# A change to a kernel

A Trainium2 kernel in raw Bass. Each change is traced through the code before it is run; then its result is given, and at the end why.

## The inputs

From the reference program:

~~~python
kernel_name = 'mk_cond_seq_d2_seqx_r4_4ecc62'
~~~

The reference program's inputs, by name, type and shape:

~~~text
x: float32 [16, 256, 256]
cond_1024: float32 [16, 256]
mask_BxS_bf1: bool [16, 256]
L0_cond_w_proj: float32 [512, 256]
L0_cond_b_proj: float32 [512]
L0_cond_rms_weight: float32 [256]
L1_cond_wq: float32 [256, 256]
L1_cond_bq: float32 [256]
L1_cond_wk: float32 [256, 256]
L1_cond_bk: float32 [256]
L1_cond_wv: float32 [256, 256]
L1_cond_bv: float32 [256]
L1_cond_wo: float32 [256, 256]
L1_cond_bo: float32 [256]
L1_cond_ln1_g: float32 [256]
L1_cond_ln1_b: float32 [256]
L1_cond_ada1_w: float32 [256, 512]
L1_cond_ada1_b: float32 [512]
L1_cond_ln2_g: float32 [256]
L1_cond_ln2_b: float32 [256]
L1_cond_ada2_w: float32 [256, 512]
L1_cond_ada2_b: float32 [512]
L1_cond_ff_w1: float32 [256, 1024]
L1_cond_ff_b1: float32 [1024]
L1_cond_ff_w2: float32 [1024, 256]
L1_cond_ff_b2: float32 [256]
~~~

## The kernel

This version passes the check below. Parts that the changes do not touch are left out, as marked.

~~~python
from contextlib import ExitStack
import numpy as np
import concourse.bass as bass
from concourse import mybir
F32 = mybir.dt.float32
F32R = mybir.dt.float32r
U8 = mybir.dt.uint8
ACT = mybir.ActivationFunctionType
ALU = mybir.AluOpType
AX = mybir.AxisListType
P = 128
NB, SEQ, D = 16, 256, 256
NH, HD = 16, 16
FF = 1024
NT = SEQ // P
KD = D // P
MF = FF // P
PAIRS = NH // 2
QUADS = NH // 4
STK = 64
VW = 32
EPS_RMS, EPS_LN, EPS_Q = 1e-6, 1e-5, 1e-5
ROUND = 1.5 * 2.0 ** 23
MASKED = 1e30
V_G, V_B, V_ADA, V_BV, V_F1, V_SPLIT, V_SEL = 0, 4, 8, 16, 18, 26, 27
V_ONE = V_SEL + NB
V_N = V_ONE + 1
B_O = 2 * D
AHEAD = 2
SETUP_COND = 10
SETUP_WSUM = SETUP_COND + 1
SETUP_WQ = SETUP_WSUM + 2 * KD + 2 + 5 * KD
SETUP_COL = SETUP_WQ + 2
SETUP_AFF = SETUP_COL + 4
SETUP_EMB = SETUP_AFF + 2
SETUP_ALL = SETUP_EMB + 1 + 4
PE_CT, PE_SUM, PE_ADA, PE_EMB, PE_BIAS = 1, 2, 3, 4, 5
def build(nc, x_in, cond, cond_t, mask, wproj_t, rows48, vecs, bias_row, rope, ident_in,
          wqkv_in, wo_in, ada1_in, ada2_in, w1_in, w2_in, out):
    with ExitStack() as ctx:
        def sb(name, shape, dt=F32):
            return ctx.enter_context(nc.sbuf_tensor(name, shape, dt))
        def pb(name, shape):
            return ctx.enter_context(nc.psum_tensor(name, shape, F32))
        def sem(name):
            return ctx.enter_context(nc.semaphore(name))
        X = sb("X", [P, NB * NT, D])
# ... lines 48 to 104 left out
        mixed = nc.dram_tensor("mixed", (2, QUADS, P, SEQ), F32, kind="Internal").ap()
        stacked = nc.dram_tensor("stacked", (2, 2, 3, 2, P, SEQ), F32, kind="Internal").ap()
        mrows = nc.dram_tensor("mrows", (NB + 1, SEQ), F32, kind="Internal").ap()
        rsums = nc.dram_tensor("rsums", (2, NH, SEQ), F32, kind="Internal").ap()
# ... lines 109 to 134 left out
        po = pb("po", [P, 2 * SEQ])
        mb = [pb(f"mb{i}", [P, 512]) for i in range(3)]
        ld = {k: sem("ld_" + k) for k in ("wp", "c16", "ident", "ada", "small", "wqkv", "wo", "w2", "w1")}
        x_loaded = [sem("x_loaded0"), sem("x_loaded1")]
# ... lines 139 to 152 left out
        stk_in = [[sem(f"stk_in{par}{u}") for u in range(2)] for par in range(2)]
        s1_done, maxed, mt_done, mrow_ready = (sem(n) for n in ("s1_done", "maxed", "mt_done", "mrow_ready"))
        max_in = [sem("max_in0"), sem("max_in1")]
        s2_done, exped, pv_done, ot_ready = (sem(n) for n in ("s2_done", "exped", "pv_done", "ot_ready"))
        v_done, v_ready, vmask_ready = sem("v_done"), sem("v_ready"), sem("vmask_ready")
        mix_put = [sem("mix_put0"), sem("mix_put1")]
        mix_in = sem("mix_in")
        sums_in, rsum_ready, rsum_put, rsum_in = (sem(n) for n in ("sums_in", "rsum_ready", "rsum_put", "rsum_in"))
        on_f, on_hi, ont_ready = (sem(n) for n in ("on_f", "on_hi", "ont_ready"))
        wo_done, x2_ready = sem("wo_done"), sem("x2_ready")
        bn2_s, mv2_ready, rstd2_s, rstd2_ready, xh2_ready = (sem(n) for n in ("bn2_s", "mv2_ready", "rstd2_s", "rstd2_ready", "xh2_ready"))
        xt2_done, h2_f, h2_hi, h2T_ready, f1_done = (sem(n) for n in ("xt2_done", "h2_f", "h2_hi", "h2T_ready", "f1_done"))
        gelued, g_hi, g_ready, f2_done, y_ready = (sem(n) for n in ("gelued", "g_hi", "g_ready", "f2_done", "y_ready"))
        stored = [sem("stored0"), sem("stored1")]
        def ff_bank(m):
            return (s1, s2)[m // 4][:, m // 2 % 2, m % 2, :]
        def wait(eng, s, value):
            if not isinstance(value, int) or value > 0:
                eng.wait_ge(s, value)
        def pipeline(eng, iteration):
            for b in range(-4, 4):
                iteration(b, b % 2, b // 2)
            with eng.Fori(0, (NB - 10) // 2) as i:
                for u in range(2):
                    iteration(i * 2 + (4 + u), u, i + 2)
            for b in range(4 + (NB - 10) // 2 * 2, NB):
                iteration(b, b % 2, b // 2)
        def live(b):
            return not isinstance(b, int) or 0 <= b < NB
        def first(b):
            return isinstance(b, int) and b == -4
        def last(b):
            return isinstance(b, int) and b == NB - 1
        def feed_forward(eng, iteration):
            for n in range(1, 4):
                iteration(n, n % 2, n // 2)
            with eng.Fori(0, (NB - 5) // 2) as i:
                for u in range(2):
                    iteration(i * 2 + (4 + u), u, i + 2)
            for n in range(4 + (NB - 5) // 2 * 2, NB + 1):
                iteration(n, n % 2, n // 2)
        block = ctx.enter_context(nc.Block())
        def by(s, per, n):
            return lambda batch: (s, batch * per + n)
        USES = [(0, 2, by(rotated, 2, 1)), (1, 0, by(mrow_ready, 2, 2)),
                (2, 2, by(rotated, 2, 2)), (1, 3, by(h_f, 1, 1)),
                (0, 4, by(x1_ready, 1, 1)), (1, 1, by(v_ready, 1, 1)),
                (2, 1, by(mrow_ready, 2, 1)), (1, -2, by(x2_ready, 1, 1))]
        U_QK, U_MT1, U_XT, U_AB, U_V, U_MT0, U_WO = (0, 2), 1, 3, 4, 5, 6, 7
        x2_bank0 = s1[:, 0].rearrange("p t n -> p (t n)")
        def bank(k):
            return mb[USES[k][0]]
        def bank_free(eng, b, k):
            m = USES[k][0]
            while True:
                b, k = (b, k - 1) if k else (b - 1, len(USES) - 1)
                if isinstance(b, int) and b < -4:
                    return
                if USES[k][0] == m and live(b + USES[k][1]):
                    break
            s, value = USES[k][2](b + USES[k][1])
            wait(eng, s, value)
        @block.sync
        def _(sp):
# ... lines 217 to 229 left out
            def load_x(b, par):
                sp.dma_start(X[:, bass.ds(b * NT, NT), :],
                             x_in[bass.ds(b * SEQ, SEQ), :].rearrange("(t p) n -> p t n", p=P)).then_inc(x_loaded[par], 16)
# ... lines 233 to 244 left out
            def maxima_to_stacks(par, u):
                sp.dma_start(qst[0:P:STK, par, 4 * u:4 * u + 4, :].bitcast(F32),
                             mrow[32 * u:32 * u + 8, :].bitcast(F32)).then_inc(max_in[u], 16)
            def put_half(n, par, hn, c, a):
                if live(n):
                    wait(sp, (hi_ready, lo_ready)[a], 2 * n + c + 1)
                    for u in range(2):
                        wait(sp, stk_in[par][u], 96 * hn)
                    for slot in (((0, 1), (2,)), ((1, 2), (0,)))[c][a]:
                        sp.dma_start(stacked[par, c, slot].rearrange("e p n -> p e n"),
                                     hl[:, par, a, c, :].rearrange("p (e n) -> p e n", e=2).bitcast(F32)).then_inc(half_put[c], 16)
            def stack_in(n, par, hn, u):
                if live(n):
                    wait(sp, s2_done, 8 * (n - 2) + 4 * (u + 1))
                    for c in range(2):
                        wait(sp, half_put[c], 48 * (n + 1))
                    done = stk_in[par][u]
                    for j in range(2):
                        for c in range(2):
                            rows = stacked[par, c].rearrange("s e p n -> (s e) (p n)")
                            g = 2 * j + u
                            sp.dma_start((qst, kst)[c][STK * j + HD:STK * (j + 1), par, 4 * u:4 * u + 4, :].bitcast(F32),
                                         rows[:, g * 32 * SEQ:(g + 1) * 32 * SEQ]).then_inc(done, 16)
                    for row, stk, first_row in ((NB, qst, 0), (n, kst, 1)):
                        src = mrows[bass.ds(row, 1), :].rearrange("(a b) n -> a b n", a=1)
                        sp.dma_start(stk[first_row:P:STK, par, 4 * u:4 * u + 4, :].bitcast(F32),
                                     src.to_broadcast([2, 4, SEQ])).then_inc(done, 16)
            def put_mixed(n, par, c):
                if live(n):
                    wait(sp, ot_ready, 4 * n + 2 * c + 2)
                    sp.dma_start(mixed[par, 2 * c:2 * c + 2].rearrange("g p n -> p g n"),
                                 oT[:, par, 2 * c:2 * c + 2, :]).then_inc(mix_put[c], 16)
            def get_mixed(n, par):
                if live(n):
                    for put in mix_put:
                        wait(sp, put, 16 * (n + 1))
                    wait(sp, rsum_ready, n)
                    wait(sp, on_f, n)
                    rows = mixed[par].rearrange("g (h r) n -> (g h) r n", r=VW)
                    sp.dma_start(sums[:], rows[:, HD, :]).then_inc(sums_in, 16)
                    rows = mixed[par].rearrange("g (q j r) n -> (g q) j (r n)", j=2, r=VW)
                    for j in range(2):
                        sp.dma_start(on[:, j, :], rows[:, j, 0:HD * SEQ]).then_inc(mix_in, 16)
            def put_rsum(n, par):
                if live(n):
                    wait(sp, rsum_ready, n + 1)
                    sp.dma_start(rsums[par].rearrange("h (k n) -> (h k) n", k=8), rsum[:]).then_inc(rsum_put, 16)
            def get_rsum(n, par):
                if live(n):
                    wait(sp, rsum_put, 16 * (n + 1))
                    wait(sp, on_f, n)
                    rows = rsums[par].rearrange("(h j o) n -> j h o n", j=2, o=1)
                    for j in range(2):
                        sp.dma_start(rbc[:, j, :], rows[j].to_broadcast([8, HD, SEQ])).then_inc(rsum_in, 16)
            def iteration(b, par, hb):
                f, s, odd = b + 2, b + 1, 1 - par
                stack_in(s, odd, hb + par, 1)
                if live(b):
                    wait(sp, mrow_ready, 2 * b + 2)
                    maxima_to_stacks(par, 1)
                put_mixed(b - 1, odd, 1)
                if live(b) and live(b + 6):
                    wait(sp, x_loaded[par], (hb + 3) * 16)
                    load_x(b + 6, par)
                get_mixed(b - 1, odd)
                put_half(f, par, hb + 1, 0, 0)
                put_half(f, par, hb + 1, 1, 0)
                put_half(f, par, hb + 1, 0, 1)
                put_rsum(b - 1, odd)
                if live(s):
                    wait(sp, mrow_ready, 2 * b + 3)
                    maxima_to_stacks(odd, 0)
                put_half(f, par, hb + 1, 1, 1)
                put_mixed(b, par, 0)
                get_rsum(b - 1, odd)
                stack_in(f, par, hb + 1, 0)
            pipeline(sp, iteration)
            put_mixed(NB - 1, 1, 1)
            get_mixed(NB - 1, 1)
            put_rsum(NB - 1, 1)
            get_rsum(NB - 1, 1)
            def store(n, par, hn):
                if live(n - 1):
                    wait(sp, y_ready, n)
                    sp.dma_start(out[bass.ds((n - 1) * SEQ, SEQ), :].rearrange("(t p) n -> p t n", p=P),
                                 yout[:, 1 - par]).then_inc(stored[1 - par], 16)
            feed_forward(sp, store)
            for s in stored:
                sp.wait_ge(s, 16 * NB // 2)
        @block.gpsimd
        def _(pool):
            g = nc.gpsimd
            g.memset(brow, 0.0).then_inc(zeroed, 1)
# ... lines 338 to 346 left out
            for c in range(2):
                for t in range(NT):
                    src = rope_sb[:, c, t, c::2].rearrange("p (a i b) -> p a i b", a=1, b=1)
                    g.tensor_copy(turn_t[:, (2 * c + t) * P:(2 * c + t + 1) * P].rearrange("p (a i b) -> p a i b", a=4, b=4),
                                  src.to_broadcast([P, 4, HD // 2, 4])).then_inc(swapped, 1)
            def scale_mixed(n):
                if live(n):
                    wait(pool, mix_in, 32 * (n + 1))
                    wait(pool, rsum_in, 32 * (n + 1))
                    wait(pool, ont_ready, n)
                    g.tensor_tensor(onf[:], on[:], rbc[:], ALU.mult).then_inc(on_f, 1)
            def on_lower(n):
                if live(n):
                    wait(pool, on_hi, n + 1)
                    g.tensor_tensor(onT[:, 1], onf[:], onT[:, 0].bitcast(F32), ALU.subtract).then_inc(ont_ready, 1)
            def iteration(b, par, hb):
                f, s, l, m, odd = b + 2, b + 1, b + 3, b + 4, 1 - par
                if live(l):
                    wait(pool, mv_ready, l + 1)
                    g.tensor_tensor(var2[:], mv[:, :, 1], eps_ln[:], ALU.add).then_inc(rstd_s, 1)
                    wait(pool, rstd_s, l + 1)
                    wait(pool, xh_ready, l)
                    g.tensor_tensor(rstd[:], var2[:], neg_half[:], ALU.pow).then_inc(rstd_ready, 1)
                if live(m):
                    wait(pool, ab_done, m)
                    g.tensor_copy(sel_b[:], vec[0:48, bass.ds(m + V_SEL, 1)].to_broadcast([48, P])).then_inc(sel_ready, 1)
                    wait(pool, squared, m + 1)
                    g.tensor_tensor(ss2[:], ss[:], eps_rms[:], ALU.add).then_inc(rin_s, 1)
                    wait(pool, rin_s, m + 1)
                    wait(pool, scaled, m)
                    g.tensor_tensor(rin[:], ss2[:], neg_half[:, 0:NT], ALU.pow).then_inc(rin_ready, 1)
                if live(s):
                    wait(pool, pv_done, 4 * b)
                    for t in range(NT):
                        a = g.tensor_copy(val[:, odd, t, :, HD:HD + 1],
                                          mask_f[:, bass.ds(s, 1), t:t + 1].to_broadcast([P, NH, 1]))
                    a.then_inc(vmask_ready, 1)
                def add(c):
                    if live(f):
                        wait(pool, rotated, 2 * f + c + 1)
                        wait(pool, hi_ready, 2 * (f - 1) + c + 1)
                        g.tensor_tensor(qk[:, c, :], rot[:, c, 0, :], rot[:, c, 1, :], ALU.add).then_inc(summed, 1)
                def lower(c):
                    if live(f):
                        wait(pool, hi_ready, 2 * f + c + 1)
                        g.tensor_tensor(hl[:, par, 1, c, :], qk[:, c, :], hl[:, par, 0, c, :].bitcast(F32), ALU.subtract).then_inc(lo_ready, 1)
                if last(b):
                    rstd2(0)
                scale_mixed(b - 2)
                add(0)
                on_lower(b - 2)
                lower(0)
                add(1)
                lower(1)
                if first(b):
                    pool.wait_ge(act_setup, 1)
                    for raw, w in qkv_weights:
                        g.tensor_tensor(w(1), raw, w(0).bitcast(F32), ALU.subtract)
                    pool.wait_ge(act_setup, 2)
                    g.tensor_tensor(wo[:, 1], wo_raw, wo[:, 0].bitcast(F32), ALU.subtract).then_inc(pool_setup, 1)
                if live(l):
                    wait(pool, h_hi, l + 1)
                    g.tensor_tensor(hT[:, odd, 1], hf[:], hT[:, odd, 0].bitcast(F32), ALU.subtract).then_inc(hT_ready, 1)
                    if isinstance(l, int) and l == 0:
                        pool.wait_ge(bias_ready, 1)
                    wait(pool, xh_ready, l + 1)
                    x1 = X[:, bass.ds(l * NT, NT), :]
                    g.tensor_tensor(x1, x1, bias_sb[:, 0:1, :].to_broadcast([P, NT, D]), ALU.add).then_inc(bo_added, 1)
                if last(b):
                    pool.wait_ge(act_setup, 4)
                    g.tensor_tensor(w1[:, 1], w1_raw[:], w1[:, 0].bitcast(F32), ALU.subtract).then_inc(pool_setup, 1)
                    h2_lower(0, 0)
                    rstd2(1)
            def rstd2(n):
                if live(n):
                    wait(pool, mv2_ready, n + 1)
                    g.tensor_tensor(var2[:], mv[:, :, 1], eps_ln[:], ALU.add).then_inc(rstd2_s, 1)
                    wait(pool, rstd2_s, n + 1)
                    wait(pool, xh2_ready, n)
                    g.tensor_tensor(rstd[:], var2[:], neg_half[:], ALU.pow).then_inc(rstd2_ready, 1)
            def h2_lower(n, par):
                if live(n):
                    wait(pool, h2_hi, n + 1)
                    g.tensor_tensor(hT[:, par, 1], hf[:], hT[:, par, 0].bitcast(F32), ALU.subtract).then_inc(h2T_ready, 1)
            def g_lower(n, par, i):
                if live(n):
                    wait(pool, g_hi, 4 * n + i + 1)
                    m = slice(2 * i, 2 * i + 2)
                    g.tensor_tensor(g_l[:, par, m, :], g_f[i], g_h[:, par, m, :].bitcast(F32), ALU.subtract).then_inc(g_ready, 1)
            def add_b2(n):
                if live(n):
                    wait(pool, xh2_ready, n + 1)
                    x2 = X[:, bass.ds(n * NT, NT), :]
                    g.tensor_tensor(x2, x2, bias_sb[:, 1:2, :].to_broadcast([P, NT, D]), ALU.add).then_inc(b2_added, 1)
            def ff_iteration(n, par, hn):
                rstd2(n + 1)
                g_lower(n, par, 0)
                g_lower(n, par, 1)
                h2_lower(n + 1, 1 - par)
                if isinstance(n, int) and n == 1:
                    scale_mixed(NB - 1)
                g_lower(n, par, 2)
                if isinstance(n, int) and n == 1:
                    on_lower(NB - 1)
                add_b2(n - 1)
                g_lower(n, par, 3)
            pipeline(pool, iteration)
            h2_lower(1, 1)
            scale_mixed(NB - 2)
            g_lower(0, 0, 0)
            on_lower(NB - 2)
            g_lower(0, 0, 1)
            g_lower(0, 0, 2)
            g_lower(0, 0, 3)
            feed_forward(pool, ff_iteration)
        @block.scalar
        def _(act):
            def exp(b, p):
                if live(b):
                    wait(act, s2_done, 8 * b + p + 1)
                    if p % 2 == 0:
                        wait(act, pv_done, 4 * b + p // 2 - 1)
                    nc.scalar.activation(prob[:, (p // 2) % 2, 2 * (p % 2):2 * (p % 2) + 2].rearrange("p j t n -> p (j t n)"),
                                         s2[:].rearrange("p j t n -> p (j t n)"), ACT.Exp,
                                         scale=1.0 / float(np.sqrt(HD))).then_inc(exped, 1)
            def mix_out(b, par, g):
                if live(b):
                    wait(act, pv_done, 4 * b + g + 1)
                    if g == 0:
                        for put in mix_put:
                            wait(act, put, 16 * (b - 1))
                    nc.scalar.copy(oT[:, par, g, :], po[:, 0:SEQ]).then_inc(ot_ready, 1)
            def hi(f, par, c):
                if live(f):
                    wait(act, summed, 2 * f + c + 1)
                    wait(act, half_put[c], 48 * (f - 1))
                    nc.scalar.copy(hl[:, par, 0, c, :], qk[:, c, :]).then_inc(hi_ready, 1)
            def maxima_row(n, u):
                if live(n):
                    wait(act, mt_done, 2 * n + u + 1)
                    wait(act, max_in[u], 16 * n)
                    nc.scalar.copy(mrow[32 * u:32 * u + 8, :], bank((U_MT0, U_MT1)[u])[32 * u:32 * u + 8, 0:SEQ]).then_inc(mrow_ready, 1)
            def on_upper(n):
                if live(n):
                    wait(act, on_f, n + 1)
                    wait(act, wo_done, n)
                    nc.scalar.copy(onT[:, 0], onf[:]).then_inc(on_hi, 1)
            def affine2(n, src):
                if live(n):
                    wait(act, xt2_done, n + 1)
                    wait(act, h2T_ready, n)
                    for k in range(KD):
                        a = nc.scalar.activation(hf[:, k, :], src[:, k * SEQ:(k + 1) * SEQ], ACT.Identity,
                                                 bias=aff[:, 1, KD + k, bass.ds(n, 1)], scale=aff[:, 0, KD + k, bass.ds(n, 1)])
                    a.then_inc(h2_f, 1)
            def gelu(n, i):
                if live(n):
                    wait(act, f1_done, 4 * n + i + 1)
                    wait(act, g_ready, 4 * (n - 1) + i + 1)
                    for u in range(2):
                        m = 2 * i + u
                        a = nc.scalar.activation(g_f[i][:, u, :], ff_bank(m), ACT.Gelu, bias=vec[:, V_F1 + m:V_F1 + m + 1])
                    a.then_inc(gelued, 1)
            def ff_iteration(n, par, hn):
                gelu(n, 0)
                gelu(n, 1)
                affine2(n + 1, mb[1])
                if isinstance(n, int) and n == 1:
                    on_upper(NB - 1)
                gelu(n, 2)
                gelu(n, 3)
            def iteration(b, par, hb):
                f, s, l, m, odd = b + 2, b + 1, b + 3, b + 4, 1 - par
                if isinstance(b, int) and b == 0:
                    act.wait_ge(w2_split, 1)
                exp(b, 0)
                mix_out(b - 1, odd, 2)
                exp(b, 1)
                if live(m):
                    wait(act, x_loaded[par], (hb + 3) * 16)
                    wait(act, rin_ready, m)
                    for t in range(NT):
                        a = nc.scalar.activation(sq_junk[:, t, :], X[:, bass.ds(m * NT + t, 1), :].rearrange("p o n -> p (o n)"),
                                                 ACT.Square, scale=1.0 / float(np.sqrt(D)), accum_out=ss[:, t:t + 1])
                    a.then_inc(squared, 1)
                if first(b):
                    setup()
                maxima_row(b, 1)
                exp(b, 2)
                mix_out(b - 1, odd, 3)
                if last(b):
                    affine2(0, x2_bank0)
                on_upper(b - 2)
                exp(b, 3)
                hi(f, par, 0)
                if live(l):
                    wait(act, xt_done, l + 1)
                    wait(act, hT_ready, l)
                    for k in range(KD):
                        a = nc.scalar.activation(hf[:, k, :], bank(U_XT)[:, k * SEQ:(k + 1) * SEQ], ACT.Identity,
                                                 bias=aff[:, 1, k, bass.ds(l, 1)], scale=aff[:, 0, k, bass.ds(l, 1)])
                    a.then_inc(h_f, 1)
                exp(b, 4)
                mix_out(b, par, 0)
                exp(b, 5)
                hi(f, par, 1)
                if live(s):
                    wait(act, v_done, s + 1)
                    wait(act, pv_done, 4 * b)
                    for t in range(NT):
                        a = nc.scalar.activation(val[:, odd, t, :, 0:HD],
                                                 bank(U_V)[:, t * D:(t + 1) * D].rearrange("p (h e) -> p h e", e=HD),
                                                 ACT.Identity, scale=mask_f[:, bass.ds(s, 1), t])
                    a.then_inc(v_ready, 1)
                maxima_row(s, 0)
                exp(b, 6)
                if live(l):
                    wait(act, h_f, l + 1)
                    wait(act, v_done, l - 1)
                    nc.scalar.copy(hT[:, odd, 0], hf[:]).then_inc(h_hi, 1)
                mix_out(b, par, 1)
                exp(b, 7)
                if isinstance(b, int) and b == -3:
                    act.wait_ge(ld["w2"], 16)
                    nc.scalar.copy(w2[:, 0], w2_raw).then_inc(act_setup, 1)
# ... lines 572 to 597 left out
                nc.scalar.copy(bcol[:], s2_flat[:, 2 * SEQ:2 * SEQ + 4]).then_inc(tables, 1)
                act.wait_ge(zeroed, 9)
                nc.scalar.copy(mask_rows[0:NB * NT, :], s2_flat[0:NB * NT, 3 * SEQ:3 * SEQ + P]).then_inc(tables, 2)
            act.wait_ge(zeroed, 7)
            nc.scalar.copy(val[:].rearrange("p u t h s -> p (u t h s)"), zero_col[:].to_broadcast([P, 2 * NT * NH * VW])).then_inc(cleared, 1)
            act.wait_ge(ld["ident"], 16)
            for stk, row in ((qst, 1), (kst, 0)):
                nc.scalar.activation(stk[:].rearrange("p u i n -> p (u i n)"), ident[:, row:row + 1].to_broadcast([P, 2 * PAIRS * SEQ]),
                                     ACT.Identity, bias=ident[:, STK + row:STK + row + 1]).then_inc(cleared, 1)
            pipeline(act, iteration)
            affine2(1, mb[1])
            mix_out(NB - 1, 1, 2)
            mix_out(NB - 1, 1, 3)
            gelu(0, 0)
            on_upper(NB - 2)
            gelu(0, 1)
            gelu(0, 2)
            gelu(0, 3)
            feed_forward(act, ff_iteration)
        @block.vector
        def _(dve):
            v = nc.vector
            count = [0]
            def step(ins):
                count[0] += 1
                ins.then_inc(dve_setup, 1)
                dve.wait_ge(dve_setup, count[0])
            dve.wait_ge(ld["c16"], 16)
            step(v.tensor_reduce(c_st[:, 0:1], c16, AX.X, ALU.max, apply_absolute_value=True))
# ... lines 627 to 641 left out
            for k in range(KD):
                for o in (0, 32):
                    step(v.tensor_copy(cqT[:, k, o:o + NB], mb[0][:, k * NB:(k + 1) * NB]))
            dve.wait_ge(pe_setup, PE_SUM)
            step(v.tensor_scalar(w_st[:, 1:2], mb[1][:, 0:1], 1.0 / (2 * D * D), EPS_Q, ALU.mult, ALU.max))
            step(v.reciprocal(w_st[:, 2:3], w_st[:, 1:2]))
            for k in range(KD):
# ... lines 649 to 659 left out
            def column(c, n):
                return vec[:, c:c + n].rearrange("p (m o) -> p m o", o=1).to_broadcast([P, n, NB])
# ... lines 662 to 667 left out
            dve.wait_ge(pe_setup, PE_EMB)
            step(v.tensor_tensor(emb, mb[2][0:48, :], r16[:, 0:2 * D], ALU.add))
            step(v.scalar_tensor_tensor(out=emb[:, 0:D], in0=emb[:, 0:D], scalar=1.0, in1=r16[:, 2 * D:3 * D],
                                        op0=ALU.add, op1=ALU.mult))
# ... lines 672 to 675 left out
            def setup_rest():
                step(v.tensor_copy(brow_h, brow[:, B_O:B_O + 2 * D]))
                step(v.scalar_tensor_tensor(out=brow_r[:], in0=brow_h.bitcast(F32), scalar=vec[:, V_SPLIT:V_SPLIT + 1], in1=brow[:, B_O:B_O + 2 * D],
                                            op0=ALU.mult, op1=ALU.add))
                step(v.tensor_copy(ones_r[:], vec[:, V_ONE:V_ONE + 1].to_broadcast([P, P])))
                step(v.tensor_copy(bv_cols, vec[:, V_BV:V_BV + KD].rearrange("p (k o) -> p k o", o=1).to_broadcast([P, KD, P])))
                assert count[0] == SETUP_ALL
            def maxima(s, p):
                if live(s):
                    u, i = p // 4, p % 4
                    wait(dve, s1_done, 8 * s + p + 1)
                    if i == 0:
                        wait(dve, mt_done, 2 * (s - 1) + u + 1)
                    dst = nmax[:, u].rearrange("p t (j i) -> p j t i", i=4)
                    v.tensor_reduce(dst[:, 8 * u:8 * u + 2, :, i:i + 1], s1[:], AX.X, ALU.max, negate=True).then_inc(maxed, 1)
            def rotate(f, c, e):
                if live(f):
# ... lines 693 to 701 left out
                    if e == 1:
                        a.then_inc(rotated, 1)
            def invert(n):
                if live(n):
                    wait(dve, sums_in, 16 * (n + 1))
                    wait(dve, rsum_put, 16 * n)
                    v.reciprocal(rsum[:], sums[:]).then_inc(rsum_ready, 1)
            def residual(n, src=None):
                if live(n):
                    wait(dve, wo_done, n + 1)
                    wait(dve, bo_added, n + 1)
                    x2 = X[:, bass.ds(n * NT, NT), :]
                    v.tensor_tensor(x2, (bank(U_WO) if src is None else src)[:].rearrange("p (t n) -> p t n", t=NT), x2, ALU.add).then_inc(x2_ready, 1)
            def iteration(b, par, hb):
                f, s, l, m = b + 2, b + 1, b + 3, b + 4
                maxima(b, 8 - AHEAD)
                residual(b - 3)
                maxima(b, 9 - AHEAD)
                if isinstance(f, int) and f == 0:
                    dve.wait_ge(pe_setup, PE_BIAS)
                    v.tensor_copy(bias_sb[:].rearrange("p a n -> p (a n)"),
                                  s1[:, 0].rearrange("p t n -> p (t n)")).then_inc(bias_ready, 1)
                    dve.wait_ge(pool_setup, 1)
                    dve.wait_ge(tables, 5)
                rotate(f, 0, 0)
                if last(b):
                    norm2(0)
                if live(l):
                    wait(dve, rstd_ready, l + 1)
                    wait(dve, xt_done, l)
                    for t in range(NT):
# ... lines 733 to 740 left out
                rotate(f, 1, 1)
                if isinstance(f, int) and f == 0:
                    dve.wait_ge(act_setup, 3)
                    v.tensor_tensor(w2[:, 1], w2_raw, w2[:, 0].bitcast(F32), ALU.subtract).then_inc(w2_split, 1)
                if last(b):
                    h2_upper(0, 0)
                maxima(s, 3)
                ab = bank(U_AB)[:].rearrange("p (ab o n) -> p ab o n", ab=2, o=1)
                if live(m):
                    wait(dve, rin_ready, m + 1)
                    wait(dve, ab_done, m + 1)
                    for t in range(NT):
                        x1 = X[:, bass.ds(m * NT + t, 1), :]
                        a = v.scalar_tensor_tensor(out=x1, in0=x1, scalar=rin[:, t:t + 1], in1=ab[:, 0],
                                                   op0=ALU.mult, op1=ALU.mult)
                    a.then_inc(scaled, 1)
                invert(b - 1)
                maxima(s, 4)
                if live(m):
                    wait(dve, scaled, m + 1)
                    x1 = X[:, bass.ds(m * NT, NT), :]
                    v.tensor_tensor(x1, x1, ab[:, 1].to_broadcast([P, NT, D]), ALU.add).then_inc(x1_ready, 1)
                if first(b):
                    setup_rest()
                maxima(s, 5)
                if live(m):
                    wait(dve, x1_ready, m + 1)
                    v.tensor_copy(wait_pad[:], ident[:, 0:1])
                    for t in range(NT):
                        a = v.bn_stats(bn[:, t, :], X[:, bass.ds(m * NT + t, 1), :].rearrange("p o n -> p (o n)"))
                    a.then_inc(bn_s, 1)
                    wait(dve, bn_s, m + 1)
                    v.tensor_copy(wait_pad[:], ident[:, 0:1])
                    for t in range(NT):
                        a = v.bn_aggr(mv[:, t, :], bn[:, t, :])
                    a.then_inc(mv_ready, 1)
                if last(b):
                    residual(b - 2)
                if last(b):
                    norm2(1)
            def h2_upper(n, par):
                if live(n):
                    wait(dve, h2_f, n + 1)
                    wait(dve, f1_done, 4 * (n - 1))
                    v.tensor_copy(hT[:, par, 0], hf[:]).then_inc(h2_hi, 1)
            def norm2(n):
                if live(n):
                    for t in range(NT):
                        a = v.bn_stats(bn[:, t, :], X[:, bass.ds(n * NT + t, 1), :].rearrange("p o n -> p (o n)"))
                    a.then_inc(bn2_s, 1)
                    wait(dve, bn2_s, n + 1)
                    v.tensor_copy(wait_pad[:], ident[:, 0:1])
                    for t in range(NT):
                        a = v.bn_aggr(mv[:, t, :], bn[:, t, :])
                    a.then_inc(mv2_ready, 1)
                    wait(dve, rstd2_ready, n + 1)
                    wait(dve, xt2_done, n)
                    for t in range(NT):
                        a = v.tensor_scalar(xh[:, t, :], X[:, bass.ds(n * NT + t, 1), :].rearrange("p o n -> p (o n)"),
                                            mv[:, t, 0:1], rstd[:, t:t + 1], ALU.subtract, ALU.mult)
                    a.then_inc(xh2_ready, 1)
            def g_upper(n, par, i):
                if live(n):
                    if i == 0:
                        wait(dve, f2_done, n - 1)
                    wait(dve, gelued, 4 * n + i + 1)
                    v.tensor_copy(g_h[:, par, 2 * i:2 * i + 2, :], g_f[i]).then_inc(g_hi, 1)
            def ff_iteration(n, par, hn):
                norm2(n + 1)
                g_upper(n, par, 0)
                g_upper(n, par, 1)
                if isinstance(n, int) and n in (1, 2):
                    residual(NB - 3 + n, mb[2 * (n % 2)])
                h2_upper(n + 1, 1 - par)
                g_upper(n, par, 2)
                g_upper(n, par, 3)
                if live(n - 1):
                    wait(dve, f2_done, n)
                    wait(dve, b2_added, n)
                    wait(dve, stored[1 - par], (hn - 1 + par) * 16)
                    v.tensor_tensor(yout[:, 1 - par], mb[2 * (1 - par)][:].rearrange("p (t n) -> p t n", t=NT),
                                    X[:, bass.ds((n - 1) * NT, NT), :], ALU.add).then_inc(y_ready, 1)
            pipeline(dve, iteration)
            h2_upper(1, 1)
            dve.wait_ge(s2_done, 8 * NB)
            g_upper(0, 0, 0)
            g_upper(0, 0, 1)
            g_upper(0, 0, 2)
            invert(NB - 1)
            g_upper(0, 0, 3)
            dve.wait_ge(summed, 2 * NB)
            feed_forward(dve, ff_iteration)
        @block.tensor
        def _(pe):
            def mm(o, lhs, rhs, start=True, stop=True):
                return nc.tensor.matmul(o, lhs, rhs, start=start, stop=stop, skip_group_check=True)
            def mm3(o, lhs, rhs, start=True, stop=True):
                mm(o, lhs[0], rhs[0], start, False)
                mm(o, lhs[0], rhs[1], False, False)
                return mm(o, lhs[1], rhs[0], False, stop)
            pe.wait_ge(ld["ident"], 16)
            pe.wait_ge(dve_setup, SETUP_COND)
            for k in range(KD):
                a = nc.tensor.transpose(mb[0][:, k * NB:(k + 1) * NB], cq16[:, k * P:(k + 1) * P], ident[0:NB, 0:NB])
            a.then_inc(pe_setup, 1)
            pe.wait_ge(zeroed, 3)
            pe.wait_ge(dve_setup, SETUP_WSUM)
            mm(mb[1][:, 0:1], all_ones[:], w_st[:, 0:1]).then_inc(pe_setup, 1)
            pe.wait_ge(ld["ada"], 48)
            for n in range(2):
# ... lines 851 to 856 left out
            for k in range(KD):
                pe.wait_ge(dve_setup, SETUP_WQ - 5 * (KD - 1 - k))
                a = mm(mb[2][0:48, :], cqT[:, k, :], wpq[:, k, :], k == 0, k == KD - 1)
            a.then_inc(pe_setup, 1)
            pe.wait_ge(swapped, 8)
# ... lines 862 to 869 left out
            def scores(b, par, p):
                if live(b):
                    if isinstance(b, int) and b == 0 and p == 0:
                        pe.wait_ge(tables, 5)
                    if p % 4 == 0:
                        wait(pe, max_in[p // 4], 16 * (b + 1))
                    wait(pe, exped, 8 * b + p)
                    for t in range(NT):
                        for j in range(2):
                            r = slice(STK * j, STK * (j + 1))
                            a = mm(s2[:, j, t, :], kst[r, par, p, t * P:(t + 1) * P], qst[r, par, p, :])
                    a.then_inc(s2_done, 1)
            def scores_for_max(s, par, hs, p):
                if live(s):
                    if isinstance(s, int) and s == 0 and p == 0:
                        pe.wait_ge(bias_ready, 1)
                    if p % 4 == 0:
# ... lines 887 to 905 left out
            def maxima_t(b, n, u):
                if live(n):
                    k = (U_MT0, U_MT1)[u]
                    wait(pe, maxed, 8 * n + 4 * (u + 1))
                    bank_free(pe, b, k)
                    for t in range(NT):
                        a = nc.tensor.transpose(bank(k)[:, t * P:(t + 1) * P], nmax[:, u, t, :], ident[:])
                    a.then_inc(mt_done, 1)
            def project_qk(b, f, par, c):
                if live(f):
                    if isinstance(f, int) and f == 0 and c == 0:
                        pe.wait_ge(dve_setup, SETUP_ALL)
                        rows = s1[:, 0].rearrange("p t n -> p (t n)")
# ... lines 919 to 932 left out
            def project_v(b, s, par):
                if live(s):
                    bank_free(pe, b, U_V)
                    for t in range(NT):
                        for k in range(KD):
                            a = mm3(bank(U_V)[:, t * D:(t + 1) * D], [hT[:, par, a, k, t * P:(t + 1) * P] for a in (0, 1)],
                                    [wqkv[:, a, k, 2 * D:3 * D] for a in (0, 1)], k == 0, k == KD - 1)
                    a.then_inc(v_done, 1)
            def project_out(b, n, dst=None):
                if live(n):
                    wait(pe, ont_ready, n + 1)
                    if dst is None:
                        bank_free(pe, b, U_WO)
                    for t in range(NT):
                        o = (bank(U_WO) if dst is None else dst)[:, t * D:(t + 1) * D]
                        for k in range(KD):
                            a = mm3(o, [onT[:, a, k, t * P:(t + 1) * P] for a in (0, 1)], [wo[:, a, k, :] for a in (0, 1)],
                                    k == 0, k == KD - 1)
                    a.then_inc(wo_done, 1)
            def rows_ab(b, l):
                if live(l):
                    wait(pe, sel_ready, l + 1)
                    bank_free(pe, b, U_AB)
                    mm(bank(U_AB)[:], sel_b[:], emb_r[:]).then_inc(ab_done, 1)
            def x_t(b, l):
                if live(l):
                    wait(pe, xh_ready, l + 1)
                    bank_free(pe, b, U_XT)
                    for k in range(KD):
                        for t in range(NT):
                            a = nc.tensor.transpose(bank(U_XT)[:, k * SEQ + t * P:k * SEQ + (t + 1) * P],
                                                    xh[:, t, k * P:(k + 1) * P], ident[:])
                    a.then_inc(xt_done, 1)
            def iteration(b, par, hb):
                f, s, l, m, odd = b + 2, b + 1, b + 3, b + 4, 1 - par
                def attend(p):
                    scores(b, par, p)
                    if p < AHEAD:
                        scores_for_max(b, par, hb, p + 8 - AHEAD)
                    else:
                        scores_for_max(s, odd, hb + par, p - AHEAD)
                    if p == 1:
                        mix(b - 1, odd, 3)
                    elif p % 2:
                        mix(b, par, p // 2 - 1)
                    if last(b) and p >= 5 and p < 7:
                        pe.wait_ge(pool_setup, 2)
                        ff1(0, 0, p - 5)
                attend(0)
                project_qk(b, f, par, 0)
                attend(1)
                maxima_t(b, b, 1)
                if last(b):
                    x2_t(0, x2_bank0)
                attend(2)
                project_qk(b, f, par, 1)
                x_t(b, l)
                attend(3)
                rows_ab(b, m)
                attend(4)
                project_v(b, s, odd)
                attend(5)
                maxima_t(b, s, 0)
                attend(6)
                project_out(b, b - 2)
                attend(7)
                if last(b):
                    x2_t(1, mb[1])
            def x2_t(n, dst):
                if live(n):
                    wait(pe, xh2_ready, n + 1)
                    wait(pe, h2_f, n)
                    for k in range(KD):
                        for t in range(NT):
                            a = nc.tensor.transpose(dst[:, k * SEQ + t * P:k * SEQ + (t + 1) * P],
                                                    xh[:, t, k * P:(k + 1) * P], ident[:])
                    a.then_inc(xt2_done, 1)
            def ff1(n, par, i):
                if live(n):
                    if i == 0:
                        wait(pe, h2T_ready, n + 1)
                    wait(pe, gelued, 4 * (n - 1) + i + 1)
                    for m in (2 * i, 2 * i + 1):
                        for k in range(KD):
                            a = mm3(ff_bank(m), [w1[:, a, k, m * P:(m + 1) * P] for a in (0, 1)],
                                    [hT[:, par, a, k, :] for a in (0, 1)], k == 0, k == KD - 1)
                    a.then_inc(f1_done, 1)
            def ff2(n, par, t, half):
                if live(n):
                    if t == 0:
                        wait(pe, g_ready, 4 * n + 2 * half + 2)
                        if half == 0:
                            wait(pe, y_ready, n - 1)
                    o = mb[2 * par][:, t * D:(t + 1) * D]
                    for m in range(4 * half, 4 * half + 4):
                        a = mm3(o, [g[:, par, m, t * P:(t + 1) * P] for g in (g_h, g_l)], [w2[:, a, m, :] for a in (0, 1)],
                                m == 0, m == MF - 1)
                    if half and t:
                        a.then_inc(f2_done, 1)
            def ff_iteration(n, par, hn):
                for i in range(4):
                    ff1(n, par, i)
                    if isinstance(n, int) and n in (1, 2) and i == 1:
                        if n == 2:
                            pe.wait_ge(y_ready, 1)
                        project_out(NB, NB - 3 + n, mb[2 * par])
                    if isinstance(n, int) and n in (2, 3) and i == 0:
                        pe.wait_ge(x2_ready, NB - 3 + n)
                    ff2(n - 1, 1 - par, i // 2, i % 2)
                    if i == 1:
                        x2_t(n + 1, mb[1])
            pipeline(pe, iteration)
            mix(NB - 1, 1, 3)
            ff1(0, 0, 2)
            ff1(0, 0, 3)
            feed_forward(pe, ff_iteration)
def kernel(**inputs):
    import concourse.bacc as _bacc
    from concourse.bass_utils import run_bass_kernel_spmd as _run
    a = {k: np.ascontiguousarray(v) for k, v in inputs.items()}
    def columns(v):
        return v.reshape(-1, P).T
# ... lines 1055 to 1091 left out
    for name, v in ins.items():
        arrays[f"in_{name}"] = v = np.ascontiguousarray(v)
        args.append(nc.dram_tensor(f"in_{name}", v.shape, mybir.dt.from_np(v.dtype), kind="ExternalInput").ap())
    args.append(nc.dram_tensor("out_0", (NB * SEQ, D), F32, kind="ExternalOutput").ap())
# ... lines 1096 to 1099 left out
~~~

## The check

Each version is built for the chip and then run in the instruction-level simulator with its race detector on. The run must end, and the outputs must be finite and agree with the reference within bounds. A version can fail by a data race, a semaphore race, a deadlock, NaN or inf, wrong values, a read of memory that it has not written, or a refusal by the build. The simulator fills memory that was never written with NaN and refuses most reads of bytes that still belong to an earlier tile.

## Change 1, to the kernel above

~~~diff
--- before.py
+++ after.py
@@ -184,12 +184,12 @@
         def last(b):
             return isinstance(b, int) and b == NB - 1
         def feed_forward(eng, iteration):
-            for n in range(1, 4):
+            for n in range(1, 6):
                 iteration(n, n % 2, n // 2)
-            with eng.Fori(0, (NB - 5) // 2) as i:
+            with eng.Fori(0, (NB - 7) // 2) as i:
                 for u in range(2):
-                    iteration(i * 2 + (4 + u), u, i + 2)
-            for n in range(4 + (NB - 5) // 2 * 2, NB + 1):
+                    iteration(i * 2 + (6 + u), u, i + 3)
+            for n in range(6 + (NB - 7) // 2 * 2, NB + 1):
                 iteration(n, n % 2, n // 2)
         block = ctx.enter_context(nc.Block())
         def by(s, per, n):
@@ -197,7 +197,7 @@
         USES = [(0, 2, by(rotated, 2, 1)), (1, 0, by(mrow_ready, 2, 2)),
                 (2, 2, by(rotated, 2, 2)), (1, 3, by(h_f, 1, 1)),
                 (0, 4, by(x1_ready, 1, 1)), (1, 1, by(v_ready, 1, 1)),
-                (2, 1, by(mrow_ready, 2, 1)), (1, -2, by(x2_ready, 1, 1))]
+                (2, 1, by(mrow_ready, 2, 1)), (1, -3, by(x2_ready, 1, 1))]
         U_QK, U_MT1, U_XT, U_AB, U_V, U_MT0, U_WO = (0, 2), 1, 3, 4, 5, 6, 7
         x2_bank0 = s1[:, 0].rearrange("p t n -> p (t n)")
         def bank(k):
@@ -271,6 +271,8 @@
                                      src.to_broadcast([2, 4, SEQ])).then_inc(done, 16)
             def put_mixed(n, par, c):
                 if live(n):
+                    if c == 0:
+                        wait(sp, mix_in, 32 * (n - 1))
                     wait(sp, ot_ready, 4 * n + 2 * c + 2)
                     sp.dma_start(mixed[par, 2 * c:2 * c + 2].rearrange("g p n -> p g n"),
                                  oT[:, par, 2 * c:2 * c + 2, :]).then_inc(mix_put[c], 16)
@@ -278,10 +280,9 @@
                 if live(n):
                     for put in mix_put:
                         wait(sp, put, 16 * (n + 1))
-                    wait(sp, rsum_ready, n)
-                    wait(sp, on_f, n)
                     rows = mixed[par].rearrange("g (h r) n -> (g h) r n", r=VW)
                     sp.dma_start(sums[:], rows[:, HD, :]).then_inc(sums_in, 16)
+                    wait(sp, on_f, n)
                     rows = mixed[par].rearrange("g (q j r) n -> (g q) j (r n)", j=2, r=VW)
                     for j in range(2):
                         sp.dma_start(on[:, j, :], rows[:, j, 0:HD * SEQ]).then_inc(mix_in, 16)
@@ -292,7 +293,6 @@
             def get_rsum(n, par):
                 if live(n):
                     wait(sp, rsum_put, 16 * (n + 1))
-                    wait(sp, on_f, n)
                     rows = rsums[par].rearrange("(h j o) n -> j h o n", j=2, o=1)
                     for j in range(2):
                         sp.dma_start(rbc[:, j, :], rows[j].to_broadcast([8, HD, SEQ])).then_inc(rsum_in, 16)
@@ -302,24 +302,28 @@
                 if live(b):
                     wait(sp, mrow_ready, 2 * b + 2)
                     maxima_to_stacks(par, 1)
+                get_rsum(b - 3, odd)
                 put_mixed(b - 1, odd, 1)
                 if live(b) and live(b + 6):
                     wait(sp, x_loaded[par], (hb + 3) * 16)
                     load_x(b + 6, par)
-                get_mixed(b - 1, odd)
                 put_half(f, par, hb + 1, 0, 0)
                 put_half(f, par, hb + 1, 1, 0)
+                get_mixed(b - 2, par)
                 put_half(f, par, hb + 1, 0, 1)
-                put_rsum(b - 1, odd)
                 if live(s):
                     wait(sp, mrow_ready, 2 * b + 3)
                     maxima_to_stacks(odd, 0)
                 put_half(f, par, hb + 1, 1, 1)
+                put_rsum(b - 2, par)
+                stack_in(f, par, hb + 1, 0)
                 put_mixed(b, par, 0)
-                get_rsum(b - 1, odd)
-                stack_in(f, par, hb + 1, 0)
             pipeline(sp, iteration)
+            get_rsum(NB - 3, 1)
             put_mixed(NB - 1, 1, 1)
+            get_mixed(NB - 2, 0)
+            put_rsum(NB - 2, 0)
+            get_rsum(NB - 2, 0)
             get_mixed(NB - 1, 1)
             put_rsum(NB - 1, 1)
             get_rsum(NB - 1, 1)
@@ -392,9 +396,9 @@
                         g.tensor_tensor(hl[:, par, 1, c, :], qk[:, c, :], hl[:, par, 0, c, :].bitcast(F32), ALU.subtract).then_inc(lo_ready, 1)
                 if last(b):
                     rstd2(0)
-                scale_mixed(b - 2)
                 add(0)
-                on_lower(b - 2)
+                scale_mixed(b - 3)
+                on_lower(b - 3)
                 lower(0)
                 add(1)
                 lower(1)
@@ -443,18 +447,18 @@
                 g_lower(n, par, 0)
                 g_lower(n, par, 1)
                 h2_lower(n + 1, 1 - par)
-                if isinstance(n, int) and n == 1:
-                    scale_mixed(NB - 1)
+                if isinstance(n, int) and n <= 2:
+                    scale_mixed(NB - 3 + n)
                 g_lower(n, par, 2)
-                if isinstance(n, int) and n == 1:
-                    on_lower(NB - 1)
+                if isinstance(n, int) and n <= 2:
+                    on_lower(NB - 3 + n)
                 add_b2(n - 1)
                 g_lower(n, par, 3)
             pipeline(pool, iteration)
             h2_lower(1, 1)
-            scale_mixed(NB - 2)
+            scale_mixed(NB - 3)
             g_lower(0, 0, 0)
-            on_lower(NB - 2)
+            on_lower(NB - 3)
             g_lower(0, 0, 1)
             g_lower(0, 0, 2)
             g_lower(0, 0, 3)
@@ -511,8 +515,8 @@
                 gelu(n, 0)
                 gelu(n, 1)
                 affine2(n + 1, mb[1])
-                if isinstance(n, int) and n == 1:
-                    on_upper(NB - 1)
+                if isinstance(n, int) and n <= 2:
+                    on_upper(NB - 3 + n)
                 gelu(n, 2)
                 gelu(n, 3)
             def iteration(b, par, hb):
@@ -536,7 +540,6 @@
                 mix_out(b - 1, odd, 3)
                 if last(b):
                     affine2(0, x2_bank0)
-                on_upper(b - 2)
                 exp(b, 3)
                 hi(f, par, 0)
                 if live(l):
@@ -548,6 +551,7 @@
                     a.then_inc(h_f, 1)
                 exp(b, 4)
                 mix_out(b, par, 0)
+                on_upper(b - 3)
                 exp(b, 5)
                 hi(f, par, 1)
                 if live(s):
@@ -609,7 +613,7 @@
             mix_out(NB - 1, 1, 2)
             mix_out(NB - 1, 1, 3)
             gelu(0, 0)
-            on_upper(NB - 2)
+            on_upper(NB - 3)
             gelu(0, 1)
             gelu(0, 2)
             gelu(0, 3)
@@ -715,7 +719,7 @@
             def iteration(b, par, hb):
                 f, s, l, m = b + 2, b + 1, b + 3, b + 4
                 maxima(b, 8 - AHEAD)
-                residual(b - 3)
+                residual(b - 4)
                 maxima(b, 9 - AHEAD)
                 if isinstance(f, int) and f == 0:
                     dve.wait_ge(pe_setup, PE_BIAS)
@@ -754,7 +758,7 @@
                         a = v.scalar_tensor_tensor(out=x1, in0=x1, scalar=rin[:, t:t + 1], in1=ab[:, 0],
                                                    op0=ALU.mult, op1=ALU.mult)
                     a.then_inc(scaled, 1)
-                invert(b - 1)
+                invert(b - 2)
                 maxima(s, 4)
                 if live(m):
                     wait(dve, scaled, m + 1)
@@ -775,7 +779,7 @@
                         a = v.bn_aggr(mv[:, t, :], bn[:, t, :])
                     a.then_inc(mv_ready, 1)
                 if last(b):
-                    residual(b - 2)
+                    residual(b - 3)
                 if last(b):
                     norm2(1)
             def h2_upper(n, par):
@@ -809,10 +813,12 @@
                 norm2(n + 1)
                 g_upper(n, par, 0)
                 g_upper(n, par, 1)
-                if isinstance(n, int) and n in (1, 2):
-                    residual(NB - 3 + n, mb[2 * (n % 2)])
+                if isinstance(n, int) and n <= 3:
+                    residual(NB - 4 + n, mb[2 * (n % 2)])
                 h2_upper(n + 1, 1 - par)
                 g_upper(n, par, 2)
+                if isinstance(n, int) and n == 1:
+                    invert(NB - 1)
                 g_upper(n, par, 3)
                 if live(n - 1):
                     wait(dve, f2_done, n)
@@ -826,7 +832,7 @@
             g_upper(0, 0, 0)
             g_upper(0, 0, 1)
             g_upper(0, 0, 2)
-            invert(NB - 1)
+            invert(NB - 2)
             g_upper(0, 0, 3)
             dve.wait_ge(summed, 2 * NB)
             feed_forward(dve, ff_iteration)
@@ -994,7 +1000,7 @@
                 attend(5)
                 maxima_t(b, s, 0)
                 attend(6)
-                project_out(b, b - 2)
+                project_out(b, b - 3)
                 attend(7)
                 if last(b):
                     x2_t(1, mb[1])
@@ -1032,12 +1038,11 @@
             def ff_iteration(n, par, hn):
                 for i in range(4):
                     ff1(n, par, i)
-                    if isinstance(n, int) and n in (1, 2) and i == 1:
-                        if n == 2:
-                            pe.wait_ge(y_ready, 1)
-                        project_out(NB, NB - 3 + n, mb[2 * par])
-                    if isinstance(n, int) and n in (2, 3) and i == 0:
-                        pe.wait_ge(x2_ready, NB - 3 + n)
+                    if isinstance(n, int) and n <= 3 and i == 1:
+                        wait(pe, y_ready, n - 1)
+                        project_out(NB, NB - 4 + n, mb[2 * par])
+                    if isinstance(n, int) and 2 <= n <= 4 and i == 0:
+                        pe.wait_ge(x2_ready, NB - 4 + n)
                     ff2(n - 1, 1 - par, i // 2, i % 2)
                     if i == 1:
                         x2_t(n + 1, mb[1])
~~~

### Trace

1. The hunks, in order.
 - `feed_forward`: five trips peeled (n=1..5), `Fori` (16-7)//2 = 4 for n=6..13, tail 14..16.
 - `USES[7]`: offset -2 becomes -3 (bank mb[1], `x2_ready`).
 - `put_mixed`: new wait `mix_in` 32*(n-1) for c==0 (DRAM `mixed`).
 - `get_mixed`: `rsum_ready` wait dropped, `on_f` wait moved after the `sums` DMA.
 - `get_rsum`: `on_f` wait dropped (`rbc`).
 - SP iteration: `get_rsum(b-3)` early, `get_mixed(b-2)` and `put_rsum(b-2)` later, `stack_in` ahead of `put_mixed(b,0)`; SP tail extended.
 - gpsimd: `scale_mixed`/`on_lower` one batch later, after `add(0)`.
 - scalar: `on_upper(b-3)` moves after `mix_out(b,par,0)`; tails shifted.
 - vector: `residual(b-4)`, `invert(b-2)`; tails shifted.
 - tensor: `project_out(b-3)`; feed-forward projections at n=1..3, `x2_ready` waits at n=2..4.

2. Peeled loop. n=6+2i+u has n//2 = 3+i, matching `i + 3`; the end is 6+8=14, so 14, 15, 16 follow. All 16 trips run, and n=4, which needs an integer for the new `x2_ready` wait, is peeled.

3. Bank mb[1]. `project_out(b, b-3)` releases by `x2_ready` (b-3)+1. At PE b=5, U_MT1 walks back to k=7 of b=4, waiting `x2_ready` 2. That is `residual(1)`, which DVE runs at b=5 (`residual(b-4)`) after `maxima(b, 6)`. `maxima(5,6)` needs only attend(0), which precedes `maxima_t`. At b=3 the walk finds -1 not live and goes on to `v_ready`. Closed by the offset -3.

4. `mixed` rewrite. Does `put_mixed(b,par,0)` overwrite a half that is still being read? `get_mixed(b-2)` brings `mix_in` to 32*(b-1), which is the new wait with n=b. The `sums` read is not in that count, but `put_rsum(b-2)` precedes on SP and waits `rsum_ready` b-1, which `invert(b-2)` gives after `sums_in` 16*(b-1). Both readers are covered.

5. `sums`, `on`, `rbc`, `rsums`. `get_mixed(n)` overwrites `sums` after SP passed `put_rsum(n-1)`, i.e. `rsum_ready` n. `on` still has `wait(sp, on_f, n)`. `get_rsum(n)` follows `get_mixed(n)` on SP, whose `on_f` n wait means `scale_mixed(n-1)` has read `rbc`. `put_rsum(n)` rewrites `rsums[par]` after that same `on_f` n, which implies `rsum_in` 32*n. No stale read here.

6. Deadlock, middle trip b=5. `on_lower(2)` needs ACT `on_upper(2)`, after exp(4) and `mix_out(5,0)`. `scale_mixed(2)` needs `get_rsum(2)`, issued early in SP trip 5 with `put_rsum(2)` from trip 4. `invert(3)` needs `get_mixed(3)`, behind `put_half(7,..,1,0)`, behind ACT `hi(7,1)`, after exp(5). scores(5) comes before `scores_for_max(6,3)`, and needs no maximum later than those DVE runs before `invert`. No cycle shows; some lines of `rotate`, `mix`, `scores_for_max` and `project_qk` are left out.

7. Tail. PE n=1 puts `project_out(13)` in mb[2], n=2 14 in mb[0] after `y_ready` 1, n=3 15 in mb[2] after `y_ready` 2. The ff2 reuse waits `x2_ready` 14, 15, 16 at n=2, 3, 4. `invert(15)` at DVE n=1 needs the sums DMA, which now precedes the `on_f` 15 wait. `scale_mixed(15)` at pool n=2 follows. This closes, apart from buffer aliases in left-out lines.

8. `mix_put`, the semaphore whose consumer moved. Each `put_mixed(n, par, c)` adds 16 to `mix_put[c]`, both parities sharing it. The waits are `wait(sp, put, 16 * (n + 1))` in `get_mixed(n)` and `wait(act, put, 16 * (b - 1))` in `mix_out(b, par, 0)`. Is put n complete before put n+1 is issued?
 Before the change, SP trip b ran `put_mixed(b-1,odd,1)`, `get_mixed(b-1)` (waiting both semaphores to 16*b), then `put_mixed(b,par,0)`. So every put was waited for before the next put on its semaphore.
 After it: trip 0 issues `put_mixed(0,0,0)`. Trip 1 issues `put_mixed(0,0,1)`, runs `get_mixed(-1)`, which is not live, then issues `put_mixed(1,1,0)`. Trip 2 issues `put_mixed(1,1,1)` and only then `get_mixed(0,0)` waits 16 on both.

9. Does another wait order put 1 after completion of put 0? `put_mixed(1,1,0)` waits `mix_in` 32*0, skipped, and `ot_ready` 6, i.e. `mix_out(1,1,1)`; ACT's earlier `mix_out(1,1,0)` waits `mix_put` 16*0, skipped. The half puts and stack loads between use other semaphores. In a middle trip, `put_mixed(5,1,0)` follows `get_mixed(3)`, which waits 64 = puts 0..3, and ACT's `mix_out(5,1,0)` also waits 64; put 4 (count 80) is waited by nobody. The same holds for `mix_put[1]`: `put_mixed(b-1,odd,1)` precedes `get_mixed(b-2)`.

10. Consequence. Two DMAs can be issued on one semaphore before `get_mixed(0)` and `mix_out(2,0,0)` wait for 16. The Trainium skill's DMA page says that a DMA's increment arrives as separate steps from engines that finish independently, that completion is not FIFO per issuing engine, and that two in-flight DMAs sharing a semaphore can satisfy the earlier wait before the earlier data land. So ≥16 could be met by part of put 0 and part of put 1 if both were in flight together. The added `mix_in` wait guards the DRAM buffer, not this count. SP queue order alone does not close it.

11. Other DMA semaphores. `mix_in` and `rsum_in`: the next batch is issued only after `on_f`, hence after the full count. `sums_in`: the next is issued after `put_rsum`. `rsum_put`: `get_rsum(b-3)` waits before `put_rsum(b-2)`. `half_put`: `stack_in(f,..,0)` waits 48*(f+1) before the next batch's puts. These stay clean.

12. Weighing. Banks, buffers and progress hold in the printed lines. The one suspect is `mix_put`: no wait on it now covers one batch's put before the next's is issued, seen at its waits from b=2 on every schedule. Any early read of `mixed` or early overwrite of `oT` would be a consequence of the same ambiguity. The forecast is a semaphore race on `mix_put`, reported before any value comparison.

Verdict before the run: it fails with a semaphore race (chance of passing: 10 in 100).

### Result

The version passed the check.

## Why change 1 passed

A near version deadlocked:

~~~text
DeadlockException: Deadlock detected!
simulate(): machine quiescent with 18 timeline(s) still parked — deadlock:
  Core 0: SP waits for PL, PL waits for SP.
  The program has branches, so an instruction said to be still to come may never run.
  Core 0: SP is stuck at I-286 (DMACopy, kernel.py:286): on_f (Sem173) is 0 and must be >= 1. PL I-1166 (TensorTensor, kernel.py:363) would add 1, but PL is stuck at it; 11 more instr
~~~

From that version to this one:

~~~diff
--- before.py
+++ after.py
@@ -281,8 +281,7 @@
                     for put in mix_put:
                         wait(sp, put, 16 * (n + 1))
-                    wait(sp, rsum_ready, n)
-                    wait(sp, on_f, n)
                     rows = mixed[par].rearrange("g (h r) n -> (g h) r n", r=VW)
                     sp.dma_start(sums[:], rows[:, HD, :]).then_inc(sums_in, 16)
+                    wait(sp, on_f, n)
                     rows = mixed[par].rearrange("g (q j r) n -> (g q) j (r n)", j=2, r=VW)
                     for j in range(2):
@@ -295,5 +294,4 @@
                 if live(n):
                     wait(sp, rsum_put, 16 * (n + 1))
-                    wait(sp, on_f, n)
                     rows = rsums[par].rearrange("(h j o) n -> j h o n", j=2, o=1)
                     for j in range(2):
@@ -305,5 +303,4 @@
                     wait(sp, mrow_ready, 2 * b + 2)
                     maxima_to_stacks(par, 1)
-                get_mixed(b - 2, par)
                 get_rsum(b - 3, odd)
                 put_mixed(b - 1, odd, 1)
@@ -313,4 +310,5 @@
                 put_half(f, par, hb + 1, 0, 0)
                 put_half(f, par, hb + 1, 1, 0)
+                get_mixed(b - 2, par)
                 put_half(f, par, hb + 1, 0, 1)
                 if live(s):
~~~

It could most easily have broken in the loop between SP and gpsimd. From n=1, `get_mixed(n)` holds SP at `wait(sp, on_f, n)`. `on_f` reaches n through `scale_mixed(n-1)`, which waits `rsum_in` 32*n, fed by `get_rsum(n-1)` on SP itself. So SP must issue `get_rsum(n-1)` before it can stop in `get_mixed(n)`. This rule comes from the code.

The passing version does so: trip b runs `get_rsum(b - 3, odd)` first and `get_mixed(b - 2, par)` only after `put_half(f, par, hb + 1, 1, 0)`. In live middle trips that put waits for `hi(f,par,1)`, which ACT runs after `on_upper(b-3)`, so `on_f` is already b-2. The tail also has `get_rsum(NB - 3, 1)` before `get_mixed(NB - 2, 0)`.

The near version had `get_mixed(b - 2, par)` just ahead of `get_rsum(b - 3, odd)`. At b=3 SP wanted `on_f` 1 for `get_mixed(1)`, while gpsimd's `scale_mixed(0)` wanted the load queued behind it. The message shows this: SP at I-286 with `on_f` 0, must be >= 1; PL I-1166, which would add 1, stuck. That PL's missing semaphore is `rsum_in` is read from the code, since the message does not name it. Moving the `on_f` wait below the `sums` DMA would not alone break that cycle.

The trace in hindsight. Steps 8 to 10 made the verdict. Their count is right: puts 0 and 1 on `mix_put[0]` can both be issued before `wait(sp, put, 16 * (n + 1))` asks for 16. The unproved move was from that count to two puts in flight together: before `put_mixed(1,1,0)`, `stack_in(3,1,..,0)` waits for the full count of half puts that SP issued after put 0. The run reported no race, and the page does not contradict it: each engine's increment lands after that engine's earlier writes. Likely the checker counts put 0 as complete once SP has waited for the full count of the later half puts on the same queue (not run). By the DMA page's strongly ordered increments, the waits on later SP DMAs close the hazard on a chip too (not run), though the pass alone does not settle it.

Step 6 reached the real place but closed it thinly: it noted `get_rsum(2)` "issued early in SP trip 5" without stating that `get_mixed(3)` in the same trip waits `on_f` 3, made by `scale_mixed(2)`. The order of those two calls in `iteration` shows the cycle avoided. Step 12's "on every schedule" holds only for the missing wait on `mix_put` itself, and its forecast of a reported race rests on the same unproved move.

To carry over. When stages of a software pipeline are shifted on an in-order issuing queue, check that each load feeding another engine is issued before the queue waits on that engine's result. Report a shared DMA semaphore as a chip hazard under the DMA page where two DMAs in flight share it and a wait asks for less than both add, after looking for waits on later DMAs of the same queue.
